# Metaformer block with a top-k pixel mixture of experts, eight images

A Trainium2 kernel in raw Bass, and a series of changes to it. Each change is traced through the code, then its result is given.

The kernel pipelines eight images through one step loop of 17 steps: in iteration `it` it normalises image it + 1, runs the two convolutions and the token output of image it, and selects pixels per expert for image it - 1. The tensor engine does the convolutions, the column sums and the spreading of statistics into PSUM, the scalar engine the Relu, squares and rsqrt pieces, the vector engine the normalisation and selection, GpSimd the adds, squares and row gathers, and SP the loads and stores. Buffers such as xs, us and w1n exist twice and alternate by par and nxt. Every crossing between engines is a counted semaphore, such as w1n_ready with two increments per image or x1_done with sixteen. After the last iteration the expert layers run on the gathered rows.

## The inputs

The reference program's inputs, by name, type and shape:

~~~text
x: float32 [8, 64, 128, 128]
L0_conv_gn_w: float32 [64]
L0_conv_gn_b: float32 [64]
L0_conv_w1: float32 [64, 64]
L0_conv_b1: float32 [64]
L0_conv_w2: float32 [64, 64]
L0_conv_b2: float32 [64]
L0_ffn_gate_w: float32 [32, 64]
L0_ffn_gate_b: float32 [32]
L0_ffn_weight1: float32 [32, 65, 256]
L0_ffn_weight2: float32 [32, 257, 64]
~~~

## The kernel

This version passes the check below. Parts that the changes do not touch are left out, as marked.

~~~python
from contextlib import ExitStack
import concourse.bass as bass
from concourse import mybir
F32 = mybir.dt.float32
F32R = mybir.dt.float32r
U32 = mybir.dt.uint32
ALU = mybir.AluOpType
ACT = mybir.ActivationFunctionType
AX = mybir.AxisListType
P = 128
C = 64
HALVES = 2
NB = 8
PIX = 128 * 128
HW = PIX // HALVES
CH = 512
SUB = 256
NCH = HW // CH
GRP = 4
NG = NCH // GRP
NE = 32
K = 8
HID = 256
EPS_C = 1e-6
EPS = 1e-5
GN_GROUP = 8
GATHERS = K * NE // P
ORDER = (0, 1, 5, 2, 3, 6, 4, 7)
SCATTERS = ((0, 0), (1, 0), (0, 1), (1, 1), (5, 0), (2, 0), (5, 1), (2, 1),
            (3, 0), (6, 0), (3, 1), (6, 1), (4, 0), (7, 0), (4, 1), (7, 1))
LOOPED = 5
def place(b):
    return (b % 2, b // 2) if b < LOOPED else (b - LOOPED + 2, 0)
PIECES = 4
PIECE = HW // 2 // PIECES
CAND = PIECES * K
MRG = 2 * CAND + PIECES
STEPS = NCH + 1
L_AT = {1: (0, 1), 2: (2, 3), 3: (4, 5), 8: (6, 7)}
C_AT = {s: tuple(range(GRP * (s - 4), GRP * (s - 3))) for s in range(4, 8)}
S_AT = {9: (0, 1), 10: (2, 3, 4, 5), 11: (6, 7, 8, 9), 12: (10, 11, 12, 13), 13: (14, 15)}
ADD_AT = {10: (0, 1), 11: (2, 3), 12: (4, 5), 13: (6, 7), 14: (8,), 15: (9,), 16: (10, 11)}
LATE_ADD_AT = {0: 12, 1: 13, 2: 14, 3: 15}
MAX_AT, FIND_AT, EXP_AT = {1: 0, 4: 1, 6: 2, 8: 3}, {2: 0, 5: 1, 7: 2, 10: 3}, {3: 0, 6: 1, 8: 2, 11: 3}
SUMX_AT = {0: (0, 1), 1: (2,), 2: (3,)}
PAIR_AT, NORM_AT = (10, 12, 14), (8, 9, 10)
MEAN_AT, RSTD_AT, GN_AT, MERGE_AT = 3, 8, 13, 11
NL, NSPREAD = 2 * PIECES, 2 * NCH
def spreads(s, p1, tl):
    def of(t):
        return ([("L", k) for k in L_AT.get(t, ())] if tl else []) + \
               ([("C", k) for k in C_AT.get(t, ())] + [("S", k) for k in S_AT.get(t, ())] if p1 else [])
    return of(s), sum(len(of(t)) for t in range(s))
def spread_pairs(it):
    if isinstance(it, int):
        return ((it + 1) * NSPREAD if it < 1 else
                2 * NSPREAD + (NL + NSPREAD) * min(it - 1, 6) + NL * max(it - 7, 0)) // 2
    return NSPREAD + (NL + NSPREAD) // 2 * (it - 1)
def chunk_of(s):
    return GRP * (s % GRP) + s // GRP
def spread_at(it, kind, k, p1, tl):
    every = [job for s in range(STEPS) for job in spreads(s, p1, tl)[0]]
    i = every.index((kind, k))
    return i % 2, spread_pairs(it) + i // 2 + 1
def mk_metaformer_kernel(nc, x, gn_w, gn_b, w1T, b1, w2T, b2, gateT, gate_b, e_w1, e_w2, *outs):
    ctx = ExitStack()
    with ctx:
        def sb(name, shape, dt=F32):
            return ctx.enter_context(nc.sbuf_tensor(name, shape, dt))
        def bank(name):
            return ctx.enter_context(nc.psum_tensor(name, [P, CH], F32))
        def sem(name):
            return ctx.enter_context(nc.semaphore(name))
# ... lines 74 to 85 left out
        gsel = sb("gsel", [P, P])
        w1bd = sb("w1bd", [P, P])
        w1n = [sb(f"w1n{i}", [P, P]) for i in range(2)]
        cen = w1n[1]
        w2bd = sb("w2bd", [P, P])
        gbd = sb("gbd", [P, C])
        gcen = sb("gcen", [P, C])
        vecs = sb("vecs", [P, 4])
        gate_bias = sb("gate_bias", [NE, 1])
        ones = junk[:, 0, 0:2 * P].bitcast(F32)
        kmask = sb("kmask", [P, 4])
        esel = sb("esel", [P, NE])
        rep = sb("rep", [NE, P])
        iota = sb("iota", [NE, 4 * CAND])
        rowoff = sb("rowoff", [P, 1])
        hi = sb("hi", [P, SUB], F32R)
        mean_s = sb("mean_s", [P, SUB], F32R)
        rstd_s = sb("rstd_s", [P, SUB], F32R)
        rstd2_s = sb("rstd2_s", [P, SUB], F32R)
# ... lines 105 to 137 left out
        def batches(ap):
            return ap.rearrange("p (b g c) -> p b g c", b=NB, g=GATHERS)
# ... lines 140 to 185 left out
        t2_done = sem("t2_done")
        ln_steps, rvar_ready, rln_done, ry_ready = (sem(n) for n in ("ln_steps", "rvar_ready", "rln_done", "ry_ready"))
        z_ready, pool_done, pooled_ready = (sem(n) for n in ("z_ready", "pool_done", "pooled_ready"))
        ew_in, l1_done, gelu_done, l2_done = (sem(n) for n in ("ew_in", "l1_done", "gelu_done", "l2_done"))
        eo_ready, ob_done, diag_ready = (sem(n) for n in ("eo_ready", "ob_done", "diag_ready"))
        pxr_done, eq_ready, z_done, add_done, row_ready = (
            sem(n) for n in ("pxr_done", "eq_ready", "z_done", "add_done", "row_ready"))
        pex_done, ebias_ready = sem("pex_done"), sem("ebias_ready")
        pool_steps, const_steps = sem("pool_steps"), sem("const_steps")
        x_h = x.rearrange("b c (h m q n) -> b h c m q n", h=HALVES, m=GRP, q=NG)
        out_ts = [o.rearrange("b (h j p t) c -> b j p h (t c)", h=HALVES, j=NCH, p=P) for o in outs]
        out_rows = [o.rearrange("b p c -> (b p) c") for o in outs]
        MEAN_STEPS, RSTD_STEPS, GN_STEPS, TAIL_STEPS = 1, 4, 7, 46
        def chunk(buf, s):
            j = chunk_of(s)
            return buf[:, CH * j:CH * (j + 1)]
        def piece(buf, i):
            return buf[:, PIECE * i:PIECE * (i + 1)]
        def used(eng, it, kind, k, p1, tl):
            bank, count = spread_at(it, kind, k, p1, tl)
            eng.wait_ge(bc_used[bank], count)
        def first(jobs):
            return len(jobs) // 2 if len(jobs) >= 4 else 0
        def wait(eng, s, value):
            if not isinstance(value, int) or value > 0:
                eng.wait_ge(s, value)
        def hold(eng, cell):
            eng.tensor_tensor(cell, second[:, 0:1], second[:, 0:1], ALU.mult)
        class Steps:
            def __init__(self, eng, s, base):
                self.eng, self.sem, self.base, self.n = eng, s, base, 0
            def __call__(self, ins):
                self.n += 1
                ins.then_inc(self.sem, 1)
                self.eng.wait_ge(self.sem, self.base + self.n)
        def newton(link, v, y, a, eps):
            link(nc.vector.scalar_tensor_tensor(out=a, in0=v, scalar=eps, in1=y, op0=ALU.add, op1=ALU.mult))
            link(nc.vector.scalar_tensor_tensor(out=a, in0=a, scalar=-0.5, in1=y, op0=ALU.mult, op1=ALU.mult))
        block = ctx.enter_context(nc.Block())
        @block.sync
        def _(sp):
            def load(b, m, slot):
                for h in range(HALVES):
                    dst = xs[slot][C * h:C * h + C, :].rearrange("c (k q n) -> c k q n", k=GRP, q=NG)[:, :, m, :]
                    src = x_h[b, h, :, :, m, :] if isinstance(b, int) else \
                        x_h[bass.ds(b, 1), h, :, :, m, :].rearrange("a c m n -> (a c) m n")
                    sp.dma_start(dst, src).then_inc(x_in[m], 16)
            for m in range(NG):
                load(0, m, 0)
            for vec, src in enumerate((gn_w, gn_b, b1, b2)):
                for h in range(HALVES):
                    sp.dma_start(vecs[C * h:C * h + C, vec:vec + 1], src.rearrange("(c a) -> c a", a=1)).then_inc(w_in, 16)
            sp.dma_start(gate_bias[:], gate_b.rearrange("(e a) -> e a", a=1)).then_inc(w_in, 16)
            sp.wait_ge(const_d, 1)
            for h in range(HALVES):
                r = slice(C * h, C * h + C)
                sp.dma_start(w1bd[r, r], w1T).then_inc(w_in, 16)
                sp.dma_start(w2bd[r, r], w2T).then_inc(w_in, 16)
                sp.dma_start(gbd[r, NE * h:NE * h + NE], gateT).then_inc(w_in, 16)
            sp.wait_ge(sumx_done, 1)
            for m in range(NG):
                load(1, m, 1)
            def load_weights(part):
                e = slice(NE // 4 * part, NE // 4 * (part + 1))
                if part == 0:
                    sp.wait_ge(grp_done, 7 * NG)
                    sp.dma_start(eb2, e_w2[:, HID, :]).then_inc(ew_in, 16)
                sp.dma_start(ew1[:, e], e_w1[e].rearrange("e d n -> d e n")).then_inc(ew_in, 16)
                for k in range(2):
                    sp.dma_start(ew2[:, e, k, :], e_w2[e, k * P:(k + 1) * P, :].rearrange("e p o -> p e o")).then_inc(ew_in, 16)
            def iteration(it, par, loads, i=None):
                for s in range(NCH + 1):
                    if isinstance(it, int) and it == NB - 1 and s in (2, 5, 8, 11):
                        load_weights((s - 2) // 3)
                    if s < NCH:
                        sp.wait_ge(tok_done, it * NCH + s + 1)
                        if isinstance(it, int):
                            q, at = place(it)
                            dst = out_ts[q][at, chunk_of(s)]
                        else:
                            dst = out_ts[par][bass.ds(i + 1 - par, 1), chunk_of(s)].rearrange("a p h n -> (a p) h n")
                        sp.dma_start(dst, tok[s % 2][:].rearrange("p h t c -> p h (t c)")).then_inc(stored[s % 2], 16)
                    if loads and (s > GRP and s % GRP == 1 or s == NCH):
                        m = NG - 1 if s == NCH else s // GRP - 1
                        sp.wait_ge(grp_done, it * NG + m + 1)
                        load(it + 2, m, par)
            iteration(0, 0, True)
            with sp.Fori(0, 2) as i:
                iteration(2 * i + 1, 1, True, i)
                iteration(2 * i + 2, 0, True, i)
            iteration(5, 1, True)
            iteration(6, 0, False)
            iteration(7, 1, False)
        @block.tensor
        def _(pe):
            def sub_sum(dst, src, s, sub, start):
                c, q = s % GRP, 2 * (s // GRP) + sub
                col = CH * chunk_of(s) if src.shape[-1] == HW else CH * (s % GRP)
                return pe.matmul(dst[32 * c:32 * c + 32], stat_w[:, q, :], src[:, col + SUB * sub:col + SUB * sub + SUB],
                                 start=start, stop=True, skip_group_check=True)
            def sum_group(dst, src, m, first):
                for sub in range(2):
                    for c in range(GRP):
                        mm = sub_sum(dst, src, GRP * m + c, sub, first and m == 0 and sub == 0)
                return mm
            def spread_chunk(dst, stat, j):
                c = j // GRP
                for sub in range(2):
                    w = 2 * C * (2 * (j % GRP) + sub)
                    mm = pe.matmul(dst[:, SUB * sub:SUB * sub + SUB], spread[32 * c:32 * c + 32, w:w + 2 * C],
                                   stat[32 * c:32 * c + 32, :], start=True, stop=True)
                return mm
            def iteration(it, par, p1, p2, tl):
                b, n, t = it, it + 1, it - 1
                nxt = 1 - par
                def spread_stat(job, i, s):
                    kind, k = job
                    if kind == "L" and k == 0:
                        pe.wait_ge(rstd2_ready, t + 1)
                    if kind == "C" and k == 0:
                        pe.wait_ge(mean_ready, n + 1)
                        if not p2:
                            pe.wait_ge(const_v, 2)
                    if kind == "S" and k == 0:
                        pe.wait_ge(rstd_ready, n + 1)
                    wait(pe, bc_used[i % 2], spread_pairs(it) + i // 2)
                    if kind == "L":
                        for h in range(2):
                            j = 2 * k + h
                            c, w = j // GRP, 4 * C * (j % GRP)
                            mm = pe.matmul(bc[i % 2][:, SUB * h:SUB * h + SUB], spread[32 * c:32 * c + 32, w:w + 4 * C:2],
                                           rstd2_s[32 * c:32 * c + 32, :], start=True, stop=True)
                    else:
                        mm = spread_chunk(bc[i % 2], mean_s if kind == "C" else rstd_s, chunk_of(k))
                    mm.then_inc(bc_filled[i % 2], 1)
                def conv1(b, par, s):
                    if s == 0:
                        pe.wait_ge(w1n_ready, 2 * (b + 1))
                    wait(pe, h_done, NCH * b + s)
                    pe.matmul(pc[:], w1n[par][:], chunk(us[par], s), start=True, stop=True).then_inc(c_done, 1)
                def conv2(s):
                    pe.wait_ge(h_done, NCH * b + s + 1)
                    wait(pe, x1_done, NCH * b + s)
                    pe.matmul(pd[:], w2bd[:], hid[s % 2][:], start=True, stop=True).then_inc(d_done, 1)
                def logits_and_tokens(s):
                    pe.wait_ge(x1_done, NCH * b + s + 1)
                    wait(pe, lcopy_done, NCH * b + s)
                    col = CH * chunk_of(s)
                    for slot in range(2):
                        mm = pe.matmul(lgp[C * slot:C * slot + C], gcen[:],
                                       xs[par][:, col + SUB * slot:col + SUB * slot + SUB], start=True, stop=True)
                    mm.then_inc(e_done, 1)
                    wait(pe, tok_done, NCH * b + s)
                    for k in range(4):
                        mm = pe.transpose(pt[:, P * k:P * k + P], xs[par][:, col + k:col + CH:4], ident[:])
                    mm.then_inc(t_done, 1)
                for s in range(STEPS):
                    jobs, before = spreads(s, p1, tl)
                    jobs = [(job, before + i, s) for i, job in enumerate(jobs)]
                    if p2 and s + 1 < NCH:
                        conv1(b, par, s + 1)
                    for job in jobs[:first(jobs)]:
                        spread_stat(*job)
                    if p2 and s >= 1:
                        logits_and_tokens(s - 1)
                    if p2 and not p1 and s in PAIR_AT:
                        spread_pixels(PAIR_AT.index(s))
                    if not p1 and not p2 and s == 4:
                        pe.wait_ge(ew_in, 16 * 13)
                        pe.wait_ge(tok_done, NCH * NB)
                        for par in range(2):
                            mm = pe.matmul(pt[C * par:C * par + C, 0:NE], eb2, ident[0:NE, 0:NE], start=True, stop=True)
                        mm.then_inc(pex_done, 1)
                        pe.wait_ge(z_ready, 1)
                        pe.wait_ge(h_done, NCH * NB)
                        pool_rows(0, 6)
                    if p2 and s < NCH:
                        conv2(s)
                    if p1 and s == GN_AT + 1:
                        pe.wait_ge(gnred_ready, 2 * (n + 1))
                        if not p2:
                            pe.wait_ge(const_p, 2)
                            pe.wait_ge(w_in, 16 * 15)
                        pe.matmul(gn_p, gsel[:], gs[:], start=True, stop=True).then_inc(gnps_done, 1)
                    if tl and s == MERGE_AT + 1:
                        pe.wait_ge(top_ready, PIECES * (t + 1))
                        pe.wait_ge(expl_done, PIECES * (t + 1))
                        if p1:
                            pe.wait_ge(rstd_ready, n + 1)
                        for r in range(4):
                            mm = pe.matmul(mrg_p[:, MRG * r:MRG * r + MRG], ident[:, NE * r:NE * r + NE], cnd[:],
                                           start=True, stop=True)
                        mm.then_inc(mrg_done, 1)
                    for job in jobs[first(jobs):]:
                        spread_stat(*job)
                    if p1 and s - 1 in C_AT:
                        m = s - 1 - min(C_AT)
                        pe.wait_ge(sqc_done, NCH * n + GRP * (m + 1))
                        sum_group(st1[:, SUB:2 * SUB], sqc[:].rearrange("p g n -> p (g n)"), m, True).then_inc(sumsq_done, 1)
                    if p2 and s >= GRP and s % GRP == 0:
                        if s == GRP and tl:
                            pe.wait_ge(var2_ready, t + 1)
                        sum_group(st2[:, 0:SUB], xs[par][:], s // GRP - 1, True)
                    if p1 and s == GN_AT + 3:
                        pe.wait_ge(gnbias_ready, n + 1)
                        pe.matmul(gnb_p, w1bd[:], gt[:, 7:8], start=True, stop=True).then_inc(gnps_done, 1)
                    if tl and s == STEPS - 1:
                        pe.wait_ge(pv_ready, t + 1)
                        pe.matmul(rep_p, rep[:], pv[:], start=True, stop=True).then_inc(rep_done, 1)
                    if p1 and s == NCH:
                        conv1(n, nxt, 0)
                    if p2 and (s > GRP and s % GRP == 1 or s == NCH):
                        m = NG - 1 if s == NCH else s // GRP - 1
                        pe.wait_ge(sqx_done, NCH * b + GRP * (m + 1))
                        sum_group(st2[:, SUB:2 * SUB], sqx[:].rearrange("p g n -> p (g n)"), m, False).then_inc(grp_done, 1)
                    if p1 and s in SUMX_AT:
                        if s == 0:
                            wait(pe, w1n_ready, 2 * n)
                            if tl and (not isinstance(it, int) or it > 1):
                                wait(pe, idx_ready, t)
                        for m in SUMX_AT[s]:
                            pe.wait_ge(x_in[m], 32 * (n + 1))
                            mm = sum_group(st1[:, 0:SUB], xs[nxt][:], m, True)
                        if m == NG - 1:
                            mm.then_inc(sumx_done, 1)
            def pool_rows(b0, b1):
                for b in range(b0, b1):
                    for g in range(GATHERS):
                        mm = pe.matmul(pc[0:C, NE * b:NE * b + NE], zs[:, b, g, :], esel[:],
                                       start=(g == 0), stop=(g == GATHERS - 1))
                mm.then_inc(pool_done, 1)
            def spread_pixels(p):
                pe.wait_ge(diag_ready, p + 1)
                wait(pe, eq_ready, p - 1)
                pe.matmul(bc[p % 2][:], ones[:], diags[p], start=True, stop=True).then_inc(pxr_done, 1)
            pe.wait_ge(const_v, 1)
            iteration(-1, 1, True, False, False)
            pe.wait_ge(w_in, 16 * 15)
            pe.matmul(pe_b[:, 0:C], cen[:], gbd[:], start=True, stop=True).then_inc(const_t, 1)
            pe.wait_ge(const_v, 3)
            iteration(0, 0, True, True, False)
# ... lines 427 to 435 left out
            for e in range(NE):
# ... lines 437 to 439 left out
                if e % 8 == 7:
                    mm.then_inc(l1_done, 1)
            for i in range(4):
                pe.wait_ge(gelu_done, i + 1)
                if i == 3:
                    pe.wait_ge(eq_ready, 4)
                for k in range(4):
                    mm = pe.transpose(t_banks[i][:, P * k:P * k + P], hg[:, CH * i + P * k:CH * i + P * k + P], ident[:])
                mm.then_inc(t2_done, 1)
            for e in range(0, NE, 2):
                if e % 8 == 0:
                    pe.wait_ge(ht_ready, e // 8 + 1)
                for k in range(2):
                    for par in range(2):
                        col = 32 * (2 * (e // 4) + k) + NB * ((e + par) % 4)
                        mm = pe.matmul(pd[C * par:C * par + C, NB * (e // 2):NB * (e // 2) + NB], ew2[:, e + par, k, :],
                                       ht[:, col:col + NB], start=(k == 0), stop=(k == 1), skip_group_check=True)
            mm.then_inc(l2_done, 1)
            pe.wait_ge(eo_ready, 1)
            def expert_rows(half):
                for i, b in enumerate(ORDER[4 * half:4 * half + 4]):
                    mm = pe.matmul((pe_b, pd)[half][:, C * i:C * i + C], eot[:, P * b:P * b + P], id2[:], start=True, stop=True)
                mm.then_inc(ob_done, 1)
            def add_rows(i):
                b = ORDER[i]
                pe.wait_ge(z_done, i + 1)
                wait(pe, row_ready, i - 1)
                for g in range(GATHERS):
                    col = GATHERS * C * (i // 2) + C * g
                    for f in range(GATHERS):
                        mm = pe.matmul(add_banks[i % 2][:, col:col + C], eq[:, b, f, P * g:P * g + P], zc[:, b, f, :],
                                       start=(f == 0), stop=(f == GATHERS - 1))
                mm.then_inc(add_done, 1)
            pe.wait_ge(eq_ready, 4)
            expert_rows(0)
# ... lines 475 to 479 left out
        def _(act):
            def rsqrt_start(v, ln, y, eps, ln_done, y_ready, count):
                nc.scalar.activation(ln, v, ACT.Ln, bias=eps).then_inc(ln_done, 1)
                act.wait_ge(ln_done, count)
                nc.scalar.activation(y, ln, ACT.Exp, scale=-0.5).then_inc(y_ready, 1)
            def token_rsqrt(part, b0, b1):
                act.wait_ge(rvar_ready, part + 1)
                n = slice(GATHERS * b0, GATHERS * b1)
                rsqrt_start(tr[:, 1, n], tr[:, 3, n], tr[:, 2, n], 0.0, rln_done, ry_ready, part + 1)
            def iteration(it, par, p1, p2, tl):
                b, n, t = it, it + 1, it - 1
                nxt = 1 - par
                def relu(b, par, s):
                    act.wait_ge(c_done, NCH * b + s + 1)
                    wait(act, d_done, NCH * b + s - 1)
                    if s == 0:
                        act.wait_ge(w1n_ready, 2 * (b + 1))
                    nc.scalar.activation(hid[s % 2][:], pc[:], ACT.Relu, bias=b1n[:, par:par + 1]).then_inc(h_done, 1)
                def square_xc(k):
                    used(act, it, "C", k, p1, tl)
                    wait(act, sumsq_done, NG * n + k // GRP)
                    nc.scalar.activation(sqc[:, k % GRP, :], chunk(us[nxt], k), ACT.Square).then_inc(sqc_done, 1)
                def square_u(k):
                    used(act, it, "S", k, p1, tl)
                    wait(act, usq_done, NCH * n + k - 1)
                    if k == 0:
                        wait(act, gnred_ready, 2 * n)
                    nc.scalar.activation(junk[:, k % 2, :], chunk(us[nxt], k), ACT.Square,
                                         accum_out=gsq[:, k:k + 1]).then_inc(usq_done, 1)
                for s in range(STEPS):
                    def squares(at, late):
                        ks = C_AT.get(at, S_AT.get(at, ())) if p1 else ()
                        for k in ks[len(ks) // 2:] if late else ks[:len(ks) // 2]:
                            (square_xc if at in C_AT else square_u)(k)
                    if p2 and s + 1 < NCH:
                        relu(b, par, s + 1)
                    squares(s - 1, True)
                    if p2 and s >= 1:
                        act.wait_ge(e_done, NCH * b + s)
                        j = chunk_of(s - 1)
                        nc.scalar.activation(lg[par][:, SUB * j:SUB * (j + 1)], lgp, ACT.Copy).then_inc(lcopy_done, 1)
                        act.wait_ge(t_done, NCH * b + s)
                        wait(act, stored[(s - 1) % 2], 16 * (8 * b + (s - 1) // 2))
                        nc.scalar.activation(tok[(s - 1) % 2][:].rearrange("p h t c -> p t h c"),
                                             pt[:].rearrange("p (t h c) -> p t h c", t=4, h=2), ACT.Copy).then_inc(tok_done, 1)
                    squares(s, False)
                    if tl and s == 0:
                        act.wait_ge(grp_done, NG * (t + 1))
                        nc.scalar.activation(ta[:], st2[:, 0:SUB], ACT.Square).then_inc(msq_done, 1)
                        act.wait_ge(var2_ready, t + 1)
                        rsqrt_start(v2[:], ta[:], y2[:], 0.0, ln2_done, y2_ready, t + 1)
                    if p1 and s == RSTD_AT:
                        act.wait_ge(sumsq_done, NG * (n + 1))
                        act.wait_ge(const_v, 2)
                        nc.scalar.activation(lnv[:], st1[:, SUB:2 * SUB], ACT.Ln, bias=gt[:, 10:11]).then_inc(lnv_done, 1)
                        act.wait_ge(lnv_done, n + 1)
                        nc.scalar.activation(y0[:], lnv[:], ACT.Exp, scale=-0.5).then_inc(y0_ready, 1)
# ... lines 537 to 555 left out
            with act.Fori(0, 3) as i:
                iteration(2 * i + 1, 1, True, True, True)
                iteration(2 * i + 2, 0, True, True, True)
            iteration(7, 1, False, True, True)
            iteration(8, 0, False, False, True)
            token_rsqrt(1, 6, NB)
            nc.scalar.preload_act_table_set("gelu_and_others")
            for i in range(4):
                act.wait_ge(l1_done, i + 1)
                nc.scalar.activation(hg[:, CH * i:CH * i + CH], h_banks[i][:], ACT.Gelu).then_inc(gelu_done, 1)
        @block.vector
        def _(dve):
            def iteration(it, par, p1, p2, tl):
                b, n, t = it, it + 1, it - 1
                nxt = 1 - par
                tail = Steps(dve, tail_steps, TAIL_STEPS * t if tl else 0)
                def pix(i):
                    return cnd[:, CAND + K * i:CAND + K * (i + 1)]
                def use_spread(job, i):
# ... lines 575 to 588 left out
                for s in range(STEPS):
# ... lines 590 to 608 left out
                    if p1 and s == GN_AT + 2:
# ... lines 610 to 614 left out
                        link(nc.vector.tensor_scalar(gt[:, 2:3], gt[:, 2:3], -1.0, EPS, ALU.mult, ALU.add))
                        nc.vector.tensor_scalar(gt[:, 3:4], gt[:, 2:3], EPS, None, ALU.max).then_inc(gnv_ready, 1)
                    if tl and s == 0:
                        dve.wait_ge(msq_done, t + 1)
# ... lines 619 to 653 left out
                    if p2 and not p1 and s == 0:
                        nc.vector.tensor_copy(idx_all[:, LOOPED:LOOPED + 1, :], px_all[:, LOOPED:LOOPED + 1, :]).then_inc(late_ready, 1)
                    if p2 and not p1 and s == 2:
                        nc.vector.memset(ones[:], 1.0)
# ... lines 658 to 670 left out
                    def pixels(half):
                        ks = slice(K // 2 * half, K // 2 * (half + 1))
                        onehot = onehots[p1]
                        shape = [NE, K // 2, 4 * CAND]
                        tail(nc.vector.tensor_tensor(onehot, iota[:].unsqueeze(1).broadcast_to(shape),
                                                     fposf[:, ks].unsqueeze(2).broadcast_to(shape), ALU.is_equal))
                        tail(nc.vector.tensor_tensor(onehot, onehot, cpix[:].unsqueeze(1).broadcast_to(shape), ALU.mult))
                        tail(nc.vector.tensor_reduce(pv[:, ks], onehot, AX.X, ALU.add))
                    if p2 and not p1 and s in NORM_AT:
                        token_norm(0, 0, 6, (NORM_AT.index(s),))
                    if p2 and not p1 and s in PAIR_AT:
                        equal_pixels(PAIR_AT.index(s))
                    if p2 and not p1 and s + 1 in PAIR_AT:
                        diagonals(PAIR_AT.index(s + 1))
                    if not p1 and not p2 and s == 0:
                        lns(nc.vector.tensor_tensor(id2[:], ident[:, 0:C], ident[:, C:P], ALU.add))
                    if not p1 and not p2 and s == 8:
                        dve.wait_ge(pex_done, 1)
                        nc.vector.tensor_copy(eb2t, pt[:, 0:NE]).then_inc(ebias_ready, 1)
                        dve.wait_ge(ebias_ready, 1)
                    if p1 and s == GN_AT:
                        for k in (NCH - 2, NCH - 1):
                            used(dve, it, "S", k, p1, tl)
                        nc.vector.tensor_reduce(gs[:, 0:1], gsum[:], AX.X, ALU.add).then_inc(gnred_ready, 1)
                    if p1 and s == GN_AT + 2:
                        dve.wait_ge(gny_ready, n + 1)
                        newton(link, gt[:, 3:4], gt[:, 4:5], gt[:, 5:6], 0.0)
                        link(nc.vector.scalar_tensor_tensor(out=gt[:, 5:6], in0=gt[:, 5:6], scalar=1.5, in1=gt[:, 4:5],
                                                            op0=ALU.add, op1=ALU.mult))
                        link(nc.vector.tensor_tensor(gt[:, 6:7], vecs[:, 0:1], gt[:, 5:6], ALU.mult))
                        nc.vector.scalar_tensor_tensor(out=gt[:, 7:8], in0=gt[:, 0:1], scalar=gt[:, 6:7], in1=vecs[:, 1:2],
                                                       op0=ALU.mult, op1=ALU.subtract).then_inc(gnbias_ready, 1)
                        nc.vector.tensor_scalar(w1n[nxt][:], w1bd[:], gt[:, 6:7], None, ALU.mult).then_inc(w1n_ready, 1)
                        assert link.n == GN_STEPS, link.n
                    if tl and s == GN_AT:
                        pixels(0)
                    if tl and s == GN_AT + 1:
                        pixels(1)
                    if tl and s == GN_AT + 2:
                        dve.wait_ge(tval_done, 2 * (t + 1))
                        tail(nc.vector.tensor_tensor_reduce(djunk[:], dexp[:], csum[:], 1.0, 0.0, ALU.mult, ALU.add, gbm[:, 2:3]))
                        tail(nc.vector.reciprocal(gbm[:, 3:4], gbm[:, 2:3]))
                    if tl and s == GN_AT + 2:
                        nc.vector.tensor_scalar(pv[:, K:2 * K], tval[:], gbm[:, 3:4], None, ALU.mult).then_inc(pv_ready, 1)
                    if p1 and s == GN_AT + 3:
                        if tl:
                            dve.wait_ge(rep_done, t + 1)
                        dve.wait_ge(gnps_done, 2 * n + 2)
                        nc.vector.tensor_tensor(b1n[:, nxt:nxt + 1], vecs[:, 2:3], gnb_p, ALU.subtract).then_inc(w1n_ready, 1)
                    if tl and s == STEPS - 1:
                        dve.wait_ge(rep_done, t + 1)
                        tail(nc.vector.tensor_tensor(pvm[:], kmask[:].unsqueeze(1).broadcast_to([P, 2 * GATHERS, 4]),
                                                     rep_p.rearrange("p (a k) -> p a k", k=4), ALU.mult))
# ... lines 724 to 755 left out
            def diagonals(p):
                pairs = px_all[:, 2 * p:2 * p + 2, :].rearrange("p b g -> p (b g)")
                shape = [P, 2 * GATHERS, P]
                nc.vector.tensor_tensor(diags[p].rearrange("p (n i) -> p n i", i=P), ident[:].unsqueeze(1).broadcast_to(shape),
                                        pairs.unsqueeze(2).broadcast_to(shape), ALU.mult).then_inc(diag_ready, 1)
            def equal_pixels(p):
                dve.wait_ge(pxr_done, p + 1)
                for i, b in enumerate((2 * p, 2 * p + 1)):
                    for f in range(GATHERS):
                        ins = nc.vector.tensor_scalar(eq[:, b, f, :], bc[p % 2][:, SUB * i:SUB * i + SUB],
                                                      px_all[:, b, f:f + 1], None, ALU.is_equal)
                ins.then_inc(eq_ready, 1)
                dve.wait_ge(eq_ready, p + 1)
            cv = Steps(dve, const_steps, 0)
            nc.vector.memset(w1bd[:], 0.0)
            nc.vector.memset(w2bd[:], 0.0)
            cv(nc.vector.memset(gbd[:], 0.0))
            nc.vector.memset(gt[:, 0:10], 0.0).then_inc(const_d, 1)
            for r in range(4):
                nc.vector.memset(rowoff[32 * r:32 * r + 32, :], float(SUB * (r // 2) + HW * (r % 2)))
            nc.vector.memset(offs[:], 0.0)
            nc.vector.memset(gt[:, 10:11], EPS_C)
            cv(nc.vector.memset(stat_w[:], 0.0))
            sw = stat_w[:].rearrange("p q m -> p (q m)")
            for h in range(HALVES):
                for d in range(2):
                    ins = nc.vector.memset(sw[C * h:C * h + C, h + 16 * d:h + 16 * d + 34 * 7 + 1:34], 1.0 / C)
# ... lines 783 to 798 left out
            cv(ins)
            nc.vector.tensor_tensor(cen[:], ident[:], cen[:], ALU.subtract).then_inc(const_v, 1)
            dve.wait_ge(const_v, 2)
            iteration(-1, 1, True, False, False)
# ... lines 803 to 829 left out
            def contributions(half):
                dve.wait_ge(ob_done, half + 1)
                shape = [P, GATHERS, C]
                for i, b in enumerate(ORDER[4 * half:4 * half + 4]):
                    nc.vector.tensor_tensor(zc[:, b], (pe_b, pd)[half][:, C * i:C * i + C].unsqueeze(1).broadcast_to(shape),
                                            tv_all[:, b].unsqueeze(2).broadcast_to(shape), ALU.mult).then_inc(z_done, 1)
            def result_rows(i):
                dve.wait_ge(add_done, i + 1)
                rv = rows_all[:, ORDER[i]].rearrange("p g c -> p (g c)")
                col = GATHERS * C * (i // 2)
                nc.vector.tensor_tensor(rv, rv, add_banks[i % 2][:, col:col + GATHERS * C], ALU.add).then_inc(row_ready, 1)
# ... lines 841 to 846 left out
        def _(pool):
# ... lines 848 to 862 left out
            def gather(b):
                last = max(b, LOOPED - 1)
                for q in range(2):
                    pool.wait_ge(stored[q], 16 * (NCH // 2) * (last + 1))
                pool.wait_ge(idx_ready, last + 1)
                pool.wait_ge(late_ready, 1)
                for g in range(GATHERS):
                    nc.gpsimd.indirect_dma_start(
                        rows_all[:, b, g, :], None, out_rows[place(b)[0]],
                        bass.IndirectOffsetOnAxis(ap=idx_all[:, b, g:g + 1], axis=0)).then_inc(rows_in[b >= 6], 16)
            def iteration(it, par, p1, p2, tl):
                b, n, t = it, it + 1, it - 1
                nxt = 1 - par
                for s in range(STEPS):
                    if p2 and not p1 and 1 <= s <= 6:
                        gather(s - 1)
                    if not p1 and not p2 and s == 0:
                        pool.wait_ge(idx_ready, NB - 1)
                        pool.wait_ge(h_done, NCH * NB)
                        nc.gpsimd.memset(pool_f, 1.0)
                        nc.gpsimd.memset(eot, 0.0).then_inc(zero_ready, 1)
                    if p2 and s in LATE_ADD_AT:
                        k = LATE_ADD_AT[s]
                        pool.wait_ge(w1n_ready, 2 * (b + 1))
                        nc.gpsimd.tensor_tensor(chunk(xs[par], k), chunk(xs[par], k), chunk(us[par], k),
                                                ALU.add).then_inc(s_done, 1)
                    if p2 and s < NCH:
                        pool.wait_ge(x1_done, NCH * b + s + 1)
                        wait(pool, grp_done, NG * b + s // GRP)
                        xc = chunk(xs[par], s)
                        nc.gpsimd.tensor_tensor(sqx[:, s % GRP, :], xc, xc, ALU.mult).then_inc(sqx_done, 1)
                    if p1:
                        for k in ADD_AT.get(s, ()):
                            used(pool, it, "S", k, p1, tl)
                            nc.gpsimd.tensor_tensor(chunk(xs[nxt], k), chunk(xs[nxt], k), chunk(us[nxt], k),
                                                    ALU.add).then_inc(s_done, 1)
# ... lines 899 to 919 left out
def kernel(x, L0_conv_gn_w, L0_conv_gn_b, L0_conv_w1, L0_conv_b1, L0_conv_w2, L0_conv_b2,
# ... lines 921 to 934 left out
    for name, a in ins.items():
        a = np.ascontiguousarray(a)
        arrays[f"in_{name}"] = a
        args.append(nc.dram_tensor(f"in_{name}", a.shape, mybir.dt.from_np(a.dtype), kind="ExternalInput").ap())
    places = [place(b) for b in range(NB)]
    names = [f"out_rows{q}" for q in range(max(q for q, _ in places) + 1)]
    for q, name in enumerate(names):
        count = sum(p[0] == q for p in places)
        args.append(nc.dram_tensor(name, (count, PIX, C), F32, kind="ExternalOutput").ap())
# ... lines 944 to 948 left out
~~~

## The check

Each version is built for the chip and then run in the instruction-level simulator with its race detector on. The run must end, and the outputs must be finite and agree with the reference within bounds. A version can fail by a data race (a PSUM bank conflict among them), a semaphore race, a deadlock, NaN or inf, wrong values, a read of memory that it has not written, or a refusal by the build. The simulator fills memory that was never written with NaN and refuses most reads of bytes that still belong to an earlier tile.

## Change 1, to the kernel above

~~~diff
--- before.py
+++ after.py
@@ -320,7 +320,7 @@
                     mm.then_inc(bc_filled[i % 2], 1)
                 def conv1(b, par, s):
                     if s == 0:
-                        pe.wait_ge(w1n_ready, 2 * (b + 1))
+                        pe.wait_ge(w1n_ready, 2 * b + 1)
                     wait(pe, h_done, NCH * b + s)
                     pe.matmul(pc[:], w1n[par][:], chunk(us[par], s), start=True, stop=True).then_inc(c_done, 1)
                 def conv2(s):
@@ -389,15 +389,15 @@
                     if p1 and s == GN_AT + 3:
                         pe.wait_ge(gnbias_ready, n + 1)
                         pe.matmul(gnb_p, w1bd[:], gt[:, 7:8], start=True, stop=True).then_inc(gnps_done, 1)
-                    if tl and s == STEPS - 1:
-                        pe.wait_ge(pv_ready, t + 1)
-                        pe.matmul(rep_p, rep[:], pv[:], start=True, stop=True).then_inc(rep_done, 1)
                     if p1 and s == NCH:
                         conv1(n, nxt, 0)
                     if p2 and (s > GRP and s % GRP == 1 or s == NCH):
                         m = NG - 1 if s == NCH else s // GRP - 1
                         pe.wait_ge(sqx_done, NCH * b + GRP * (m + 1))
                         sum_group(st2[:, SUB:2 * SUB], sqx[:].rearrange("p g n -> p (g n)"), m, False).then_inc(grp_done, 1)
+                    if tl and s == STEPS - 1:
+                        pe.wait_ge(pv_ready, t + 1)
+                        pe.matmul(rep_p, rep[:], pv[:], start=True, stop=True).then_inc(rep_done, 1)
                     if p1 and s in SUMX_AT:
                         if s == 0:
                             wait(pe, w1n_ready, 2 * n)
@@ -702,11 +702,10 @@
                                                        op0=ALU.mult, op1=ALU.subtract).then_inc(gnbias_ready, 1)
                         nc.vector.tensor_scalar(w1n[nxt][:], w1bd[:], gt[:, 6:7], None, ALU.mult).then_inc(w1n_ready, 1)
                         assert link.n == GN_STEPS, link.n
-                    if tl and s == GN_AT:
+                    if tl and s == GN_AT + 1:
                         pixels(0)
-                    if tl and s == GN_AT + 1:
+                    if tl and s == GN_AT + 2:
                         pixels(1)
-                    if tl and s == GN_AT + 2:
                         dve.wait_ge(tval_done, 2 * (t + 1))
                         tail(nc.vector.tensor_tensor_reduce(djunk[:], dexp[:], csum[:], 1.0, 0.0, ALU.mult, ALU.add, gbm[:, 2:3]))
                         tail(nc.vector.reciprocal(gbm[:, 3:4], gbm[:, 2:3]))
~~~

The change lowers conv1's first-chunk wait on w1n_ready to 2 * b + 1, issues the rep_p matmul after conv1 and the grp_done sums, and runs pixels one step later. Two things are to be checked: whether w1n[par] is complete at that count while b1n is still guarded for relu, and whether rep_done can be reached without the b1n increment that itself waits on it.

In vector step 15 (`GN_AT + 2`) the write of `w1n[nxt][:]` raises w1n_ready, and in step 16 the write of `b1n[:, nxt:nxt + 1]` raises it again. With two increments per image from one strict FIFO queue, count 2 * n + 1 is the w1n write of image n. conv1(n, nxt, 0) asks for that count and, of the two, reads w1n only. relu, which reads b1n, keeps `act.wait_ge(w1n_ready, 2 * (b + 1))`. Both operands are guarded.

The b1n write waits for rep_done at t + 1. Ahead of rep_p the tensor engine needs gnbias_ready n + 1, w1n_ready 2 * n + 1 and pv_ready t + 1, all raised in vector step 15, the last one after pixels(0) and pixels(1) have passed through `tail`. It needs h_done 16 * n, already demanded by conv2(15). It needs sqx_done 16 * n, which follows x1_done, already demanded by logits_and_tokens(15). None is the b1n increment, so rep_done arrives first and b1n follows. The next iteration's st1 sums still wait for both w1n_ready increments, hence for the read of gnb_p.

Verdict: it passes the check.

Result: the version passed the check.

## Change 2, to the kernel above

~~~diff
--- before.py
+++ after.py
@@ -389,15 +389,15 @@
                     if p1 and s == GN_AT + 3:
                         pe.wait_ge(gnbias_ready, n + 1)
                         pe.matmul(gnb_p, w1bd[:], gt[:, 7:8], start=True, stop=True).then_inc(gnps_done, 1)
-                    if tl and s == STEPS - 1:
-                        pe.wait_ge(pv_ready, t + 1)
-                        pe.matmul(rep_p, rep[:], pv[:], start=True, stop=True).then_inc(rep_done, 1)
                     if p1 and s == NCH:
                         conv1(n, nxt, 0)
                     if p2 and (s > GRP and s % GRP == 1 or s == NCH):
                         m = NG - 1 if s == NCH else s // GRP - 1
                         pe.wait_ge(sqx_done, NCH * b + GRP * (m + 1))
                         sum_group(st2[:, SUB:2 * SUB], sqx[:].rearrange("p g n -> p (g n)"), m, False).then_inc(grp_done, 1)
+                    if tl and s == STEPS - 1:
+                        pe.wait_ge(pv_ready, t + 1)
+                        pe.matmul(rep_p, rep[:], pv[:], start=True, stop=True).then_inc(rep_done, 1)
                     if p1 and s in SUMX_AT:
                         if s == 0:
                             wait(pe, w1n_ready, 2 * n)
@@ -702,11 +702,10 @@
                                                        op0=ALU.mult, op1=ALU.subtract).then_inc(gnbias_ready, 1)
                         nc.vector.tensor_scalar(w1n[nxt][:], w1bd[:], gt[:, 6:7], None, ALU.mult).then_inc(w1n_ready, 1)
                         assert link.n == GN_STEPS, link.n
-                    if tl and s == GN_AT:
+                    if tl and s == GN_AT + 1:
                         pixels(0)
-                    if tl and s == GN_AT + 1:
+                    if tl and s == GN_AT + 2:
                         pixels(1)
-                    if tl and s == GN_AT + 2:
                         dve.wait_ge(tval_done, 2 * (t + 1))
                         tail(nc.vector.tensor_tensor_reduce(djunk[:], dexp[:], csum[:], 1.0, 0.0, ALU.mult, ALU.add, gbm[:, 2:3]))
                         tail(nc.vector.reciprocal(gbm[:, 3:4], gbm[:, 2:3]))
~~~

The change issues the rep_p matmul after conv1 and the grp_done sums in the last step, and runs pixels(0) and pixels(1) one step later. Two things are to be checked: whether both halves of pv are written before pv_ready is raised, and whether conv1's wait for w1n_ready at 2 * (b + 1) can be met before rep_done is raised.

pixels(half) writes pv[:, 0:4] or pv[:, 4:8], and each of its instructions goes through `tail`, which waits for that instruction's completion. pixels(0) now runs in vector step 14 and pixels(1) in step 15, ahead of the pv[:, 8:16] write that raises pv_ready. All of pv is complete at that point, so this place holds.

The b1n write in vector step 16 is the second of two w1n_ready increments per image, and under tl it stands behind `dve.wait_ge(rep_done, t + 1)`. In iterations -1 and 0 tl is False, so w1n_ready reaches 4. In iteration 1, n is 2 and t is 0, and the w1n write of step 15 makes it 5.

In step 16 the tensor engine issues gnb_p and then conv1(2, nxt, 0), whose `pe.wait_ge(w1n_ready, 2 * (b + 1))` needs 6. The sixth increment is the b1n write, which needs rep_done at 1. That increment belongs to the rep_p matmul, which now follows conv1 and the grp_done sums in the same instruction stream. Each engine waits for the other, and the run cannot end.

Verdict: it deadlocks.

Result: the version deadlocked.

~~~text
DeadlockException: Deadlock detected!
simulate(): machine quiescent with 6 timeline(s) still parked — deadlock:
  Core 0: PE waits for DVE, DVE waits for PE.
  The program has branches, so an instruction said to be still to come may never run.
  Core 0: PE is stuck at I-1884 (EventSemaphore, just before kernel.py:325): w1n_ready (Sem131) is 5 and must be >= 6. DVE I-5127 (TensorScalarPtr, kernel.py:703) adds 1 on each pass of its loop, and DVE is stuck in that loop at I-5154; 3 more instructions would add to it.
  Core 0: DVE is stuck at I-5154 (RegisterAlu, just before kernel.py:718): rep_done (Sem156) is 0 and must be >= 1. PE I-1896 (Matmult, kernel.py:400) would add 1, but comes 10 instructions after I-1884, where PE is stuck; 3 more instructions would add to it.
[cut]
~~~

## Change 3, on top of change 1

~~~diff
--- before.py
+++ after.py
@@ -522,7 +522,11 @@
                         wait(act, stored[(s - 1) % 2], 16 * (8 * b + (s - 1) // 2))
                         nc.scalar.activation(tok[(s - 1) % 2][:].rearrange("p h t c -> p t h c"),
                                              pt[:].rearrange("p (t h c) -> p t h c", t=4, h=2), ACT.Copy).then_inc(tok_done, 1)
-                    squares(s, False)
+                    if p1:
+                        for k in C_AT.get(s, ()):
+                            square_xc(k)
+                        for k in S_AT.get(s, ()):
+                            square_u(k)
                     if tl and s == 0:
                         act.wait_ge(grp_done, NG * (t + 1))
                         nc.scalar.activation(ta[:], st2[:, 0:SUB], ACT.Square).then_inc(msq_done, 1)
@@ -562,7 +566,7 @@
             nc.scalar.preload_act_table_set("gelu_and_others")
             for i in range(4):
                 act.wait_ge(l1_done, i + 1)
-                nc.scalar.activation(hg[:, CH * i:CH * i + CH], h_banks[i][:], ACT.Gelu).then_inc(gelu_done, 1)
+                nc.scalar.activation(ht[:, P * i:P * i + P], h_banks[i][:, 0:P], ACT.Gelu).then_inc(gelu_done, 1)
         @block.vector
         def _(dve):
             def iteration(it, par, p1, p2, tl):
~~~

The change replaces squares(s, False) with loops over all of C_AT and S_AT for the step, keeping squares(s - 1, True), and makes Gelu write ht from part of each bank. Two things are to be checked: whether sqc_done and usq_done still count each square once, and whether hg is written before the transposes signalled by t2_done read it.

In step s the new loops square every chunk listed in C_AT and S_AT, and squares(s - 1, True) still squares the second half of the previous step's list. In iteration -1, C_AT[4] is (0, 1, 2, 3): step 4 issues four square_xc calls, and step 5 opens with square_xc(2) and square_xc(3) again. Both calls for k = 2 write sqc[:, 2, :]. The repeat waits for the same bc_used count as the first, and for sumsq_done at 4 * 0 + 2 // 4 = 0, which `wait` skips. No wait on sqc_done stands between the two writes, so they are unordered and race.

The count is wrong as well: 24 increments of sqc_done per image for 16 chunks. It reaches 8 after square_xc(5), so the second sum, waiting for 8, can read slots 2 and 3 before chunks 6 and 7 are squared. That would harm a chip too.

The Gelu line is a further fault. It now fills ht, while the transposes counted by t2_done still read hg after gelu_done. It runs after iteration(8), so the sqc race in iteration -1 is met first.

Verdict: it fails with a data race.

Result: the version failed with a data race.

~~~text
RaceCondition: Single-core race (core 0)
WRITE(sqc) without proper synchronization with prior op WRITE(sqc) which is Activation instruction #3, but this WRITE is only synchronized with Activation instructions through #0.
Prior Instruction I-3067 : ACT Activation wait:S[bc_used0]>=2 out=[dt.float32@sqc_set+1024:[[2048, 128], [1, 512]]] in=[dt.float32@us0_set+4096:[[8192, 128], [1, 512]], 0, 1, 0] func=ActivationFunctionType.Square  update:S[sqc_done]++1
Current Instruction I-3071 : ACT Activation wait:S[bc_used0]>=2 out=[dt.float32@sqc_set+1024:[[2048, 128], [1, 512]]] in=[dt.float32@us0_set+4096:[[8192, 128], [1, 512]], 0, 1, 0] func=ActivationFunctionType.Square  update:S[sqc_done]++1
~~~
